# A change to a kernel

A Trainium2 kernel in raw Bass. Each change is traced through the code before it is run; then its result is given, and at the end why.

## The inputs

The reference program's inputs, by name, type and shape:

~~~text
r_ds_input: float32 [2048, 13]
r_sp_input: int32 [2048, 26]
L0_rec_emb_tables: float32 [26, 12500, 32]
L0_rec_lin_tables: float32 [26, 12500, 1]
L0_rec_lin_w: float32 [1, 13]
L0_rec_lin_b: float32 [1]
L0_rec_w1: float32 [256, 45]
L0_rec_b1: float32 [256]
L0_rec_w2: float32 [128, 256]
L0_rec_b2: float32 [128]
L0_rec_fw: float32 [1, 128]
L0_rec_fb: float32 [1]
~~~

## The kernel

This version passes the check below. Parts that the changes do not touch are left out, as marked.

~~~python
import itertools
import concourse.bass as bass
from concourse import mybir
from contextlib import ExitStack
def build_deep_fm(nc, dense_rows, dense_cols, sparse, cols, table, tabs, w1x, w2t, b2c, fwc, linw, out):
    fp32 = mybir.dt.float32
    bf16 = mybir.dt.bfloat16
    fp16 = mybir.dt.float16
    f32r = mybir.dt.float32r
    i32 = mybir.dt.int32
    ALU = mybir.AluOpType
    ACT = mybir.ActivationFunctionType
    AX = mybir.AxisListType
    P = 128
    X, B = w1x.shape[0], dense_rows.shape[1]
    TILES = B // P
    F = sparse.shape[1] // TILES
    CATS = table.shape[0] // F
    W = table.shape[1]
    E = W - 1
    H1 = w1x.shape[1]
    H2 = w2t.shape[1]
    HC = H1 // P
    MMF = tabs.shape[0]
    J, CHUNKS = 14, 7
    CS = J * W
    TW = CHUNKS * CS
    assert tabs.shape[2] == TW
    TB = 4
    N = TB * P
    BLOCKS = TILES // TB
    SUMMED = MMF - 1
    A0, B0 = 2 * TB, TILES - 2
    PEF = [MMF if A0 <= t < A0 + TB or t >= B0 else SUMMED for t in range(TILES)]
    GF = [F - PEF[t] for t in range(TILES)]
    GMAX = max(GF)
    SQ, SUM, BOTH = slice(0, E), slice(E, 2 * E), slice(E, E + W)
    LIN = slice(2 * E, 2 * E + 1)
    X_PAIRS, X_LIN, X_DENSE = slice(0, E), slice(E, W), slice(W, X)
    V = E + W
    D = linw.shape[1]
    RING = 4
    SLOTS = 3 * CHUNKS
    R = MMF * TILES
    FIRST_ACT = 2
    PIECE = [0, 3, 5, CHUNKS]
    PIECES = len(PIECE) - 1
    def casts_until(f, k):
        return CHUNKS * f + (k + 1 if f < MMF - 1 else sum(k >= c for c in PIECE))
    MUL, SHIFT = 293, 12
    assert all(h * MUL >> SHIFT == h // J for h in range(J * CHUNKS))
    JOBS = [(f, b * TB) for f in range(SUMMED) for b in range(BLOCKS)] + [(SUMMED, A0), (SUMMED, B0)]
    NJ = len(JOBS)
    SIZE = [TB] * (NJ - 1) + [2]
    PAIR = [sum(SIZE[:j]) // 2 for j in range(NJ)]
    PAIRS = sum(SIZE) // 2
    CANDS = 3
    DVE_GATES = [3] * (NJ - 4) + [2] * 4
    ACT_GATES = [CHUNKS - n for n in DVE_GATES]
    DVE_UNTIL = [sum(DVE_GATES[:j]) for j in range(NJ + 1)]
    ACT_UNTIL = [sum(ACT_GATES[:j]) for j in range(NJ + 1)]
    FIRST_OF = [min(j for j, (g, t) in enumerate(JOBS) if g == f) for f in range(MMF)]
    SUMMED_OF = [JOBS.index((SUMMED - 1, b * TB)) for b in range(BLOCKS)]
    APART = [t for t in range(TILES) if PEF[t] > SUMMED]
    CHUNK_AT = {(FIRST_OF[f - 1] + c // 2, c % 2): (f, c) for f in range(1, MMF - 1) for c in range(CHUNKS)}
    CASTS = {FIRST_OF[MMF - 2] + g: (MMF - 1, g) for g in range(PIECES)}
    TILE_AT = {2 * t + 2: t for t in range(TILES - 5)}
    TILE_AT[NJ - 7] = TILES - 5
    TILE_IN = {NJ - 4: TILES - 4, NJ - 3: TILES - 3}
    LAST = TILES - 1
    SPLIT = GF[LAST] - 5
    END_PARTS = [range(SPLIT, GF[LAST] - 2), range(GF[LAST] - 2, GF[LAST])]
    def gathered_until(t):
        return 16 * sum(GF[u] for u in range(t % RING, t + 1, RING))
    def codes_until(j):
        return 16 * (j // 3 + (j % 3 > 0))
    TURN, L1A, L1B, L2, L3 = range(5)
    AT = {(0, 6): TURN, (1, 6): L1A, (2, 2): L1B, (3, 0): L2, (3, 5): L3}
    GROUPS = [range(0, TB), range(TB, 2 * TB), range(B0 - 2, B0), range(A0, A0 + TB), range(B0, B0 + 1), range(B0 + 1, TILES)]
    PAIR_G, A_G, E_G, F_G = range(2, 6)
    HIDDEN = {SUMMED_OF[0] + 2: 0, SUMMED_OF[1] + 2: 1}
    AT_A = {(2, 3): TURN, (2, 6): L1A, (3, 1): L1B, (3, 4): L2}
    HALVES = (0, 4)
    AHEAD = 400
    LET_OF = [[30, 30, 30, 440, 40, 40, 40, 340]] + [[135, 101] * TB] * (NJ - 5) + [[175] * 8, [175] * 8, [150] * 8, [280] * 4]
    LET = [0] + list(itertools.accumulate(itertools.chain.from_iterable(LET_OF)))
    assert len(LET) == 1 + sum(SIZE) * len(HALVES)
    assert AHEAD + LET[-1] > 100 * sum(GF)
    def begun_until(n):
        return min(h for h in range(len(LET)) if AHEAD + LET[h] > 100 * n)
    COLS = [slice(g[0] % TB * P, g[-1] % TB * P + P) for g in GROUPS]
    SAMPLES = [slice(g[0] * P, g[-1] * P + P) for g in GROUPS]
    codes_dram = nc.dram_tensor("codes_dram", (R, P), fp16).ap()
    ctx = ExitStack()
    with ctx:
        def sb(name, shape, dt=fp32):
            return ctx.enter_context(nc.sbuf_tensor(name, shape, dt))
        def pb(name, shape, dt=fp32):
            return ctx.enter_context(nc.psum_tensor(name, shape, dt))
        def sem(name):
            return ctx.enter_context(nc.semaphore(name))
        field_base = sb("field_base", [P, F], i32)
        idx_raw = sb("idx_raw", [P, TILES * F], i32)
        idx_wrap = sb("idx_wrap", [P, TILES * F], i32)
        row_idx = sb("row_idx", [P, TILES * F], i32)
        rows = [sb(f"rows{k}", [P, GMAX * W]) for k in range(RING)]
        squares = sb("squares", [P, GMAX * E])
        sums = sb("sums", [P, 2, V])
        end_rows = sb("end_rows", [P, GF[LAST] - SPLIT, V])
        col_raw = sb("col_raw", [R, P], i32)
        col_wrap = sb("col_wrap", [R, P], i32)
        col_hi = sb("col_hi", [R, P], i32)
        col_code = sb("col_code", [R, P], fp16)
        codes = [sb(f"codes{k}", [P, N], fp16) for k in range(3)]
# ... lines 115 to 135 left out
        ident = sb("ident", [P, P])
        ident16 = sb("ident16", [P, P], fp16)
# ... lines 138 to 151 left out
        bank_a = pb("bank_a", [P, N])
        bank_b = pb("bank_b", [P, N])
        end = [cand[(PAIRS + k) % CANDS] for k in range(2)]
        TOTAL = [bank_b, bank_b, bank_b, bank_a, bank_b, bank_b]
        H1A = [bank_b, bank_b, bank_b] + [end[0][:, 0, :]] * 3
        H1B = [bank_b, bank_b, bank_b] + [end[0][:, 1, :]] * 3
        H2P = [bank_b, bank_b, bank_b] + [end[1][:, 0, :]] * 3
        YP = [bank_b, bank_b, bank_b, end[1][:, 1, :], bank_a, bank_a]
        idx_in = sem("idx_in")
        cols_in = sem("cols_in")
        weights_in = sem("weights_in")
        stage_in = sem("stage_in")
        first_in = [sem(f"first_in{c}") for c in range(CHUNKS)]
        codes_out = sem("codes_out")
        codes_in = [sem(f"codes_in{k}") for k in range(3)]
        made_ids = sem("made_ids")
        made_idle = sem("made_idle")
        made_ident = sem("made_ident")
        consts_made = sem("consts_made")
        idx_step = sem("idx_step")
        idx_set = sem("idx_set")
        col_step = sem("col_step")
# ... lines 174 to 179 left out
        key_spread = sem("key_spread")
        key_copied = sem("key_copied")
        distance_made = sem("distance_made")
        dve_gates = sem("dve_gates")
        act_gates = sem("act_gates")
# ... lines 185 to 209 left out
        y_summed = sem("y_summed")
        y_made = sem("y_made")
        stored = [sem(f"stored{k}") for k in range(2)]
        block = ctx.enter_context(nc.Block(no_gpsimd_drain=True))
        @block.sync
        def _(sp):
            sp.dma_start(idx_raw[:, :], sparse).then_inc(idx_in, 16)
            sp.dma_start(col_raw[:, :], cols).then_inc(cols_in, 16)
            for c in range(CHUNKS):
                sp.dma_start(stage[:, c * CS:(c + 1) * CS], tabs[0, :, c * CS:(c + 1) * CS]).then_inc(first_in[c], 16)
            sp.wait_ge(col_step, 8)
            sp.dma_start(codes_dram, col_code[:, :]).then_inc(codes_out, 16)
            sp.dma_start(xT[X_DENSE, :], dense_rows).then_inc(weights_in, 16)
            sp.dma_start(w1_sb[:, :], w1x).then_inc(weights_in, 16)
            sp.dma_start(w2_sb[:, :, :], w2t.rearrange("(c p) n -> p c n", p=P)).then_inc(weights_in, 16)
            sp.dma_start(b2_sb[:, :], b2c).then_inc(weights_in, 16)
            sp.dma_start(fw_sb[:, :], fwc).then_inc(weights_in, 16)
            sp.dma_start(linw_sb[:, :], linw).then_inc(weights_in, 16)
            sp.dma_start(dense_sb[:, :, :].rearrange("p t d -> p (t d)"), dense_cols).then_inc(weights_in, 16)
            sp.wait_ge(codes_out, 16)
            def load_codes(j):
                f, t = JOBS[j]
                src = codes_dram[f * TILES + t:f * TILES + t + SIZE[j], :].rearrange("t p -> (t p)")
                sp.dma_start(codes[j % 3][:, 0:SIZE[j] * P],
                             src.unsqueeze(0).broadcast_to([P, SIZE[j] * P])).then_inc(codes_in[j % 3], 16)
            for j in range(1, 4):
                load_codes(j)
            for f in range(1, MMF):
                sp.wait_ge(low_made, casts_until(f - 1, CHUNKS - 1))
                sp.dma_start(stage[:, :], tabs[f, :, :]).then_inc(stage_in, 16)
                for j in range(FIRST_OF[f - 1] + 4, min(FIRST_OF[f] + 4, NJ)):
                    sp.wait_ge(distance_made, ACT_UNTIL[j - 2])
                    sp.wait_ge(key_copied, j - 3)
                    load_codes(j)
            for m in range(len(GROUPS)):
                sp.wait_ge(y_made, m + 1)
                sp.dma_start(out[SAMPLES[m], :].rearrange("n o -> o n"), y[:, m % 2, COLS[m]]).then_inc(stored[m % 2], 16)
            sp.wait_ge(stored[0], 16 * 3)
            sp.wait_ge(stored[1], 16 * 3)
        @block.gpsimd
        def _(pool):
            pool.iota(field_base[:, :], pattern=[[CATS, F]], base=0, channel_multiplier=0).then_inc(made_ids, 1)
            pool.iota(key_i[:, 0, :], pattern=[[P, CHUNKS]], base=0, channel_multiplier=1).then_inc(made_ids, 1)
            pool.iota(key_i[:, 1, :], pattern=[[-P, CHUNKS]], base=0, channel_multiplier=-1).then_inc(made_ids, 1)
            pool.iota(sub_i[:, :], pattern=[[1, J]], base=0, channel_multiplier=0).then_inc(made_ids, 1)
            pool.memset(ident[:, :], 0.0).then_inc(made_ident, 1)
            pool.wait_ge(made_ident, 1)
            pool.affine_select(out=ident[:, :], in_=ident[:, :], compare_op=ALU.not_equal, fill=1.0,
                               base=0, pattern=[[-1, P]], channel_multiplier=1).then_inc(made_ident, 1)
            for t in range(TILES):
                if t < 2:
                    pool.wait_ge(idx_set, t + 1)
                if t >= RING:
                    pool.wait_ge(reduced, 2 * (t - RING + 1))
                pool.nop(nofuse=True)
                for g in range(GF[t]):
                    n = sum(GF[:t]) + g
                    if begun_until(n) > 0:
                        pool.wait_ge(half_tile_begun, begun_until(n))
                        pool.nop(nofuse=True)
                    at = t * F + F - GF[t] + g
                    to, landed = rows[t % RING][:, g * W:(g + 1) * W], gathered[t % RING]
                    if t == LAST and g >= SPLIT:
                        to, landed = end_rows[:, g - SPLIT, BOTH], gathered_end[g in END_PARTS[1]]
                    pool.indirect_dma_start(
                        out=to, out_offset=None, in_=table[:, :],
                        in_offset=bass.IndirectOffsetOnAxis(ap=row_idx[:, at:at + 1], axis=0),
                    ).then_inc(landed, 16)
        @block.vector
        def _(dve):
            def table_rows(step, t0, t1):
                c = slice(t0 * F, t1 * F)
                nc.vector.tensor_scalar(idx_wrap[:, c], idx_raw[:, c], 0, CATS, ALU.is_lt,
                                        ALU.mult).then_inc(idx_step, 1)
                dve.wait_ge(idx_step, step + 1)
                nc.vector.scalar_tensor_tensor(idx_wrap[:, c], idx_raw[:, c], CATS - 1, idx_wrap[:, c], ALU.min,
                                               ALU.add).then_inc(idx_step, 1)
                dve.wait_ge(idx_step, step + 2)
                nc.vector.scalar_tensor_tensor(
                    row_idx[:, c].rearrange("p (t f) -> p t f", f=F), idx_wrap[:, c].rearrange("p (t f) -> p t f", f=F),
                    0, field_base[:, :].unsqueeze(1).broadcast_to([P, t1 - t0, F]), ALU.max, ALU.add).then_inc(idx_set, 1)
            def find_subs():
                nc.vector.tensor_scalar(sub_hi[:, :].rearrange("p (t f) -> p t f", f=MMF),
                                        idx_wrap[:, :].rearrange("p (t f) -> p t f", f=F)[:, :, 0:MMF], 0, None,
                                        ALU.max).then_inc(sub_step, 1)
                dve.wait_ge(sub_step, 1)
                nc.vector.tensor_scalar(sub_hi[:, :], sub_hi[:, :], 7, None, ALU.arith_shift_right).then_inc(sub_step, 1)
                dve.wait_ge(sub_step, 2)
                nc.vector.tensor_scalar(sub_work[:, :], sub_hi[:, :], MUL, None, ALU.mult).then_inc(sub_step, 1)
                dve.wait_ge(sub_step, 3)
                nc.vector.tensor_scalar(sub_work[:, :], sub_work[:, :], SHIFT, None,
                                        ALU.arith_shift_right).then_inc(sub_step, 1)
                dve.wait_ge(sub_step, 4)
                nc.vector.scalar_tensor_tensor(sub_of[:, :], sub_work[:, :], -J, sub_hi[:, :], ALU.mult,
                                               ALU.add).then_inc(sub_step, 1)
            def make_mask(b):
                t = slice(b * TB, (b + 1) * TB)
                c = slice(b * TB * MMF, (b + 1) * TB * MMF)
                nc.vector.tensor_tensor(mask[:, t, :, :].rearrange("p t f s -> p (t f) s"),
                                        sub_of[:, c].unsqueeze(2).broadcast_to([P, TB * MMF, J]),
                                        sub_id[:, :].unsqueeze(1).broadcast_to([P, TB * MMF, J]),
                                        ALU.is_equal).then_inc(mask_made, 1)
            def make_gates(j, k0, k1):
                if j == 0:
                    dve.wait_ge(key_spread, 1)
                else:
                    dve.wait_ge(key_copied, j)
                for k in range(k0, k1):
                    g = j * CHUNKS + k
                    if g >= SLOTS:
                        dve.wait_ge(gates_used, g - SLOTS + 1)
                    nc.vector.tensor_scalar(gates[:, g % SLOTS, 0:SIZE[j] * P], bank_a[:, 0:SIZE[j] * P], key_of[:, k:k + 1], None,
                                            ALU.is_equal).then_inc(dve_gates, 1)
            def low_piece(f, c0, c1):
                dve.wait_ge(high_made, casts_until(f, c1 - 1))
                nc.vector.tensor_tensor(low[f % 2][:, c0:c1, :].rearrange("p c m -> p (c m)"),
                                        stage[:, c0 * CS:c1 * CS],
                                        high[f % 2][:, c0:c1, :].rearrange("p c m -> p (c m)"),
                                        ALU.subtract).then_inc(low_made, 1)
            def low_chunk(f, c):
                dve.wait_ge(high_shown, (f - 1) * CHUNKS + c + 1)
                nc.vector.tensor_tensor(low[f % 2][:, c, :], stage[:, c * CS:(c + 1) * CS], bank_b[:, 0:CS],
                                        ALU.subtract).then_inc(low_made, 1)
            def pick(j, h):
# ... lines 334 to 342 left out
                nc.vector.tensor_tensor(masked[p % 2][:, :, :].rearrange("p t (s w) -> p t s w", w=W),
                                        cand[p % CANDS][:, :, 0:CS].rearrange("p t (s w) -> p t s w", w=W),
                                        mask[:, t:t + 2, f, :].unsqueeze(3).broadcast_to([P, 2, J, W]),
                                        ALU.mult).then_inc(picked, 1)
                dve.wait_ge(picked, p + 1)
                to = picks[:, t:t + 2, f, :]
# ... lines 349 to 366 left out
            def sum_dense():
                dve.wait_ge(weights_in, 16 * 7)
                nc.vector.tensor_tensor(dense_sb[:, :, :], dense_sb[:, :, :],
                                        linw_sb[:, :].unsqueeze(1).broadcast_to([P, TILES, D]),
                                        ALU.mult).then_inc(dense_summed, 1)
                dve.wait_ge(dense_summed, 1)
                nc.vector.tensor_reduce(dense_lin[:, :], dense_sb[:, :, :], AX.X, ALU.add).then_inc(dense_summed, 1)
            def sum_picks(b, i0, i1, parts):
                c = slice(b * TB + i0, b * TB + i1)
                dve.wait_ge(pick_summed, 2 * (SUMMED_OF[b] + 1))
                dve.wait_ge(reduced, 2 * min(b * TB + TB, B0))
                nc.vector.tensor_reduce(pick_sums[:, c, BOTH], picks[:, c, 0:parts, :].rearrange("p t f w -> p t w f"),
                                        AX.X, ALU.add).then_inc(picks_reduced, 1)
            def add_dense(b, n):
                c = slice(b * TB, (b + 1) * TB)
                dve.wait_ge(dense_summed, 2)
                dve.wait_ge(picks_reduced, n)
                nc.vector.tensor_tensor(pick_sums[:, c, V - 1], pick_sums[:, c, V - 1], dense_lin[:, c],
                                        ALU.add).then_inc(lin_added, 1)
            def sum_pick_squares(b, i0, i1, parts, n):
                c = slice(b * TB + i0, b * TB + i1)
                dve.wait_ge(picks_squared, n)
                nc.vector.tensor_reduce(pick_sums[:, c, SQ], pick_sq[:, c, 0:parts, :].rearrange("p t f e -> p t e f"),
                                        AX.X, ALU.add).then_inc(picks_reduced, 1)
            def sum_rows(t, n, f0, f1, to, to_sq):
                nc.vector.tensor_reduce(to, rows[t % RING][:, f0 * W:f1 * W]
                                        .rearrange("p (f w) -> p w f", w=W), AX.X, ALU.add).then_inc(reduced, 1)
                dve.wait_ge(squared, n + 1)
                nc.vector.tensor_reduce(to_sq, squares[:, f0 * E:f1 * E]
                                        .rearrange("p (f e) -> p e f", e=E), AX.X, ALU.add).then_inc(reduced, 1)
            def sum_tile(t):
                dve.wait_ge(gathered[t % RING], gathered_until(t))
                sum_rows(t, t, 0, GF[t], picks[:, t, SUMMED, :], pick_sq[:, t, SUMMED, :])
            def make_x(m):
                w = COLS[m]
                dve.wait_ge(sums_squared, m + 1)
                nc.vector.tensor_tensor(xT[X_PAIRS, SAMPLES[m]], sum_sq[SUM, w], TOTAL[m][SQ, w], ALU.subtract).then_inc(x_made, 1)
            def copy_lin(m):
                dve.wait_ge(folded, m + 1)
                nc.vector.tensor_copy(xT[X_LIN, SAMPLES[m]], TOTAL[m][LIN, COLS[m]]).then_inc(lin_copied, 1)
            def relu1(m, c):
                w = COLS[m]
                dve.wait_ge(h1_done, m * HC + c + 1)
                nc.vector.tensor_scalar(h1[:, c, w], (H1A, H1B)[c][m][:, w], 0.0, None, ALU.max).then_inc(h1_made[c], 1)
            def add_lin(m):
                w = COLS[m]
                dve.wait_ge(y_done, m + 1)
                dve.wait_ge(lin_copied, m + 1)
                if m >= 2:
                    dve.wait_ge(stored[m % 2], 16 * (m // 2))
                nc.vector.tensor_tensor(y[:, m % 2, w], YP[m][0:1, w], xT[X_LIN, SAMPLES[m]],
                                        ALU.add).then_inc(y_summed, 1)
            nc.vector.memset(idle[:, :], 0.0).then_inc(made_idle, 1)
            dve.wait_ge(idx_in, 16)
            dve.wait_ge(made_ids, 1)
            table_rows(0, 0, 1)
            dve.wait_ge(made_ident, 2)
            nc.vector.tensor_copy(ident16[:, :], ident[:, :]).then_inc(consts_made, 1)
            dve.wait_ge(cols_in, 16)
            nc.vector.tensor_scalar(col_wrap[:, :], col_raw[:, :], 0, CATS, ALU.is_lt, ALU.mult).then_inc(col_step, 1)
            dve.wait_ge(col_step, 1)
            nc.vector.scalar_tensor_tensor(col_wrap[:, :], col_raw[:, :], CATS - 1, col_wrap[:, :], ALU.min,
                                           ALU.add).then_inc(col_step, 1)
            dve.wait_ge(col_step, 2)
            nc.vector.tensor_scalar(col_raw[:, :], col_wrap[:, :], 0, None, ALU.max).then_inc(col_step, 1)
            dve.wait_ge(col_step, 3)
            nc.vector.tensor_scalar(col_hi[:, :], col_raw[:, :], 7, None, ALU.arith_shift_right).then_inc(col_step, 1)
            nc.vector.tensor_scalar(col_wrap[:, :], col_raw[:, :], P - 1, None, ALU.bitwise_and).then_inc(col_step, 1)
            dve.wait_ge(col_step, 5)
            nc.vector.tensor_scalar(col_hi[:, :], col_hi[:, :], MUL, None, ALU.mult).then_inc(col_step, 1)
            dve.wait_ge(col_step, 6)
            nc.vector.tensor_scalar(col_raw[:, :], col_hi[:, :], SHIFT, None, ALU.arith_shift_right).then_inc(col_step, 1)
            dve.wait_ge(col_step, 7)
            nc.vector.scalar_tensor_tensor(col_code[:, :], col_raw[:, :], P, col_wrap[:, :], ALU.mult,
                                           ALU.add).then_inc(col_step, 1)
            dve.wait_ge(made_ids, 4)
            nc.vector.tensor_copy(key_of[:, :], key_i[:, 0, :]).then_inc(consts_made, 1)
            nc.vector.tensor_copy(minus_key[:, :], key_i[:, 1, :]).then_inc(consts_made, 1)
            nc.vector.memset(one[:, :], 1.0).then_inc(consts_made, 1)
            dve.wait_ge(consts_made, 4)
            for k in range(CHUNKS):
                low_piece(0, k, k + 1)
                if k < DVE_GATES[0]:
                    make_gates(0, k, k + 1)
            make_gates(1, 0, DVE_GATES[1])
            table_rows(2, 1, TILES)
            nc.vector.tensor_copy(sub_id[:, :], sub_i[:, :]).then_inc(consts_made, 1)
            find_subs()
            dve.wait_ge(consts_made, 5)
            dve.wait_ge(sub_step, 5)
            make_mask(0)
            for j in range(NJ - 2):
# ... lines 459 to 516 left out
        def _(act):
            def high_piece(f, c0, c1):
                nc.scalar.copy(high[f % 2][:, c0:c1, :].rearrange("p c m -> p (c m)"),
                               stage[:, c0 * CS:c1 * CS]).then_inc(high_made, 1)
            def high_chunk(f, c):
                if c == 0:
                    act.wait_ge(stage_in, 16 * f)
                    if f >= 2:
                        act.wait_ge(gates_used, FIRST_OF[f - 1] * CHUNKS)
                high_piece(f, c, c + 1)
                act.wait_ge(high_made, casts_until(f, c))
                act.wait_ge(low_made, casts_until(f, c) - 1)
                nc.scalar.copy(bank_b[:, 0:CS], high[f % 2][:, c, :]).then_inc(high_shown, 1)
            def copy_keys(j):
                act.wait_ge(codes_in[j % 3], codes_until(j))
                act.wait_ge(dve_gates, DVE_UNTIL[j])
                nc.scalar.copy(bank_a[:, 0:SIZE[j] * P], codes[j % 3][:, 0:SIZE[j] * P]).then_inc(key_copied, 1)
            def measure(j, k):
                c = DVE_GATES[j] + k
                keys = bank_b if j == 0 else codes[j % 3]
                nc.scalar.activation(distance[:, k, 0:SIZE[j] * P], keys[:, 0:SIZE[j] * P], ACT.Square,
                                     bias=minus_key[:, c:c + 1]).then_inc(distance_made, 1)
            def clip(j, k):
                g = j * CHUNKS + DVE_GATES[j] + k
                act.wait_ge(distance_made, ACT_UNTIL[j] + k + 1)
                if g >= SLOTS:
                    act.wait_ge(gates_used, g - SLOTS + 1)
                nc.scalar.activation(gates[:, g % SLOTS, 0:SIZE[j] * P], distance[:, k, 0:SIZE[j] * P], ACT.Relu, bias=one[:, 0:1],
                                     scale=-1.0).then_inc(act_gates, 1)
            def make_gates(j, k0, k1):
                act.wait_ge(act_gates, ACT_UNTIL[j - 1] + min(k1, ACT_GATES[j - 1]))
                for k in range(k0, k1):
                    measure(j, k)
                for k in range(k0, k1):
                    clip(j, k)
            def square_picks(b, i0, i1):
                c = slice(b * TB + i0, b * TB + i1)
                act.wait_ge(pick_summed, 2 * (SUMMED_OF[b] + 1))
                nc.scalar.activation(pick_sq[:, c, 0:SUMMED, :], picks[:, c, 0:SUMMED, 0:E],
                                     ACT.Square).then_inc(picks_squared, 1)
            def square_last(i0, i1):
                act.wait_ge(pick_summed, PAIRS - 3 + i1 // 2 if i1 <= TB else PAIRS - 1 + i1 - TB)
                nc.scalar.activation(last_picks[:, i0:i1, SQ], last_picks[:, i0:i1, SUM],
                                     ACT.Square).then_inc(last_squared, 1)
            def square_rows(t, at, f0, f1):
                if at >= 1:
                    act.wait_ge(reduced, 2 * at)
                nc.scalar.activation(
                    squares[:, f0 * E:f1 * E].rearrange("p (f e) -> p f e", e=E),
                    rows[t % RING][:, f0 * W:f1 * W].rearrange("p (f w) -> p f w", w=W)[:, :, 0:E],
                    ACT.Square).then_inc(squared, 1)
            def square_tile(t):
                act.wait_ge(gathered[t % RING], gathered_until(t))
                square_rows(t, t, 0, GF[t])
            def square_sums(m):
                w = COLS[m]
                act.wait_ge(folded, m + 1)
                if m >= 1:
                    act.wait_ge(x_made, m)
                nc.scalar.activation(sum_sq[SUM, w], TOTAL[m][SUM, w], ACT.Square).then_inc(sums_squared, 1)
                if m < F_G:
                    nc.scalar.copy(xT[X_LIN, SAMPLES[m]], TOTAL[m][LIN, w]).then_inc(lin_copied, 1)
            def relu1(m, c):
                w = COLS[m]
                act.wait_ge(h1_done, m * HC + c + 1)
                nc.scalar.activation(h1[:, c, w], (H1A, H1B)[c][m][:, w], ACT.Relu).then_inc(h1_made[c], 1)
            def relu2(m):
                w = COLS[m]
                act.wait_ge(h2_done, m + 1)
                nc.scalar.activation(h2[:, w], H2P[m][:, w], ACT.Relu, bias=b2_sb[:, 0:1]).then_inc(h2_made, 1)
            def sigmoid(m):
                w = COLS[m]
                act.wait_ge(y_summed, m + 1)
                nc.scalar.activation(y[:, m % 2, w], y[:, m % 2, w], ACT.Sigmoid).then_inc(y_made, 1)
            def square_end(part):
                f = slice(END_PARTS[part][0] - SPLIT, END_PARTS[part][-1] + 1 - SPLIT)
                act.wait_ge(gathered_end[part], 16 * len(END_PARTS[part]))
                nc.scalar.activation(end_rows[:, f, SQ], end_rows[:, f, SUM], ACT.Square).then_inc(end_squared, 1)
            def last_sigmoid(m):
                w = COLS[m]
                act.wait_ge(y_done, m + 1)
                act.wait_ge(stored[m % 2], 16 * (m // 2))
                nc.scalar.activation(y[:, m % 2, w], YP[m][0:1, w], ACT.Sigmoid).then_inc(y_made, 1)
            for c in range(CHUNKS):
                act.wait_ge(first_in[c], 16)
                if c == DVE_GATES[0]:
                    act.wait_ge(consts_made, 4)
                    act.wait_ge(key_spread, 2)
                if c >= DVE_GATES[0]:
                    measure(0, c - DVE_GATES[0])
                high_piece(0, c, c + 1)
                if c >= DVE_GATES[0]:
                    clip(0, c - DVE_GATES[0])
            copy_keys(1)
            make_gates(1, 0, ACT_GATES[1])
            act.wait_ge(weights_in, 16 * 7)
            for j in range(NJ - 2):
                if j in HIDDEN:
                    square_sums(HIDDEN[j])
                copy_keys(j + 2)
# ... lines 617 to 627 left out
                if j in CASTS:
                    f, g = CASTS[j]
                    if g == 0:
                        act.wait_ge(stage_in, 16 * f)
                        if f >= 2:
                            act.wait_ge(gates_used, FIRST_OF[f - 1] * CHUNKS)
                    high_piece(f, PIECE[g], PIECE[g + 1])
                if (j, 1) in CHUNK_AT:
# ... lines 636 to 675 left out
        def _(pe):
            def chunk(j, i, k):
                f = JOBS[j][0]
                g = j * CHUNKS + k
                if i == 0:
                    if k < DVE_GATES[j]:
                        pe.wait_ge(dve_gates, DVE_UNTIL[j] + k + 1)
                    else:
                        pe.wait_ge(act_gates, ACT_UNTIL[j] + (k - DVE_GATES[j]) + 1)
                    if j == FIRST_OF[f] and (f < MMF - 1 or k in PIECE):
                        pe.wait_ge(low_made, casts_until(f, k))
                to = cand[(PAIR[j] + i // 2) % CANDS][:, i % 2, 0:CS]
                gate = gates[:, g % SLOTS, i * P:(i + 1) * P]
                first = nc.tensor.matmul(to, gate, high[f % 2][:, k, :], start=(k == 0), stop=False)
                if k in HALVES:
                    first.then_inc(half_tile_begun, 1)
                last = nc.tensor.matmul(to, gate, low[f % 2][:, k, :], start=False, stop=(k == CHUNKS - 1))
                if i == SIZE[j] - 1:
                    last.then_inc(gates_used, 1)
                elif i == 1 and k == CHUNKS - 1:
                    last.then_inc(half_matched, 1)
                elif j == NJ - 1 and k == CHUNKS - 1:
                    last.then_inc(first_matched, 1)
            def turn(m, t, parts=()):
                last = turn_picks(m, t, not parts and t not in APART)
                if t in APART:
                    last = turn_last_picks(m, t, not parts)
                for at in parts:
                    last = turn_rows(m, t, at, at == parts[-1])
                return last
            def turn_picks(m, t, end_of=False):
                c = slice(t % TB * P, (t % TB + 1) * P)
                return nc.tensor.matmul(TOTAL[m][0:V, c], pick_sums[:, t, :], ident[:, :], start=True, stop=end_of)
            def turn_last_picks(m, t, end_of):
                c = slice(t % TB * P, (t % TB + 1) * P)
                i = APART.index(t)
                pe.wait_ge(last_squared, i // 2 + 1 if i < TB else i - TB + 3)
                return nc.tensor.matmul(TOTAL[m][0:V, c], last_picks[:, i, :], ident[:, :], start=False, stop=end_of)
            def turn_rows(m, t, at, end_of):
                c = slice(t % TB * P, (t % TB + 1) * P)
                pe.wait_ge(reduced, 2 * (B0 + at) + 2)
                return nc.tensor.matmul(TOTAL[m][0:V, c], sums[:, at, :], ident[:, :], start=False, stop=end_of)
            def layer1(m, k):
                w = COLS[m]
                pe.wait_ge(x_made, m + 1)
                if k == 0:
                    pe.wait_ge(lin_copied, m + 1)
                elif H1A[m] is H1B[m]:
                    pe.wait_ge(h1_made[0], m + 1)
                nc.tensor.matmul((H1A, H1B)[k][m][:, w], w1_sb[:, k * P:(k + 1) * P], xT[:, SAMPLES[m]], start=True,
                                 stop=True).then_inc(h1_done, 1)
            def layer2(m):
                w = COLS[m]
                if H1A[m] is H1B[m]:
                    pe.wait_ge(h1_made[1], m + 1)
                for k in range(HC):
                    pe.wait_ge(h1_made[k], m + 1)
                    last = nc.tensor.matmul(H2P[m][:, w], w2_sb[:, k, :], h1[:, k, w], start=(k == 0), stop=(k == HC - 1))
                last.then_inc(h2_done, 1)
            def layer3(m):
                w = COLS[m]
                pe.wait_ge(h2_made, m + 1)
                nc.tensor.matmul(YP[m][0:1, w], fw_sb[:, :], h2[:, w], start=(m < F_G), stop=True).then_inc(y_done, 1)
            def linear(m):
                pe.wait_ge(y_summed, m)
                nc.tensor.matmul(YP[m][0:1, COLS[m]], one[X_LIN, :], xT[X_LIN, SAMPLES[m]], start=True, stop=False)
            def turn_group(m, reductions, dense):
                pe.wait_ge(y_summed, m)
                pe.wait_ge(picks_reduced, reductions)
                pe.wait_ge(lin_added, dense)
                for t in GROUPS[m]:
                    last = turn(m, t)
                last.then_inc(folded, 1)
            spare = cand[(PAIRS - 1) % CANDS][:, 0, :]
            def idle_products(count):
                for n in range(count):
                    nc.tensor.matmul(spare, idle[:, 0:P], idle[:, :], start=True, stop=True)
            pe.wait_ge(made_idle, 1)
            idle_products(14)
            pe.wait_ge(consts_made, 1)
            pe.wait_ge(col_step, 8)
            for bank in (bank_a, bank_b):
                for t in range(TB):
                    last = nc.tensor.matmul(bank[:, t * P:(t + 1) * P], ident16[0:TB, t:t + 1].broadcast_to([TB, P]),
                                            col_code[0:TB, :], start=True, stop=True)
                last.then_inc(key_spread, 1)
            idle_products(2)
            for k in range(CHUNKS):
                for i in range(TB):
                    chunk(0, i, k)
            for j in range(1, NJ - 1):
                for i in range(TB):
                    p = PAIR[j] + i // 2
                    if i % 2 == 0 and p >= CANDS:
                        pe.wait_ge(picked, p - CANDS + 1)
                    for k in range(CHUNKS):
                        chunk(j, i, k)
                        if j in HIDDEN and (i, k) in AT:
                            m, step = HIDDEN[j], AT[i, k]
                            if step == TURN:
                                pe.wait_ge(weights_in, 16 * 7)
                                pe.wait_ge(w1_scaled, 1)
                                turn_group(m, 2 * m + 2, m + 1)
                            elif step == L2:
# ... lines 780 to 792 left out
            j = NJ - 1
            pe.wait_ge(picked, PAIRS - CANDS)
            for k in range(2):
                chunk(j, 0, k)
            layer3(PAIR_G)
            pe.wait_ge(dve_gates, DVE_UNTIL[NJ])
            for t in GROUPS[A_G][:2]:
                turn(A_G, t)
# ... lines 801 to 828 left out
            for part in range(2):
                pe.wait_ge(end_squared, part + 1)
                for g in END_PARTS[part]:
                    last = nc.tensor.matmul(TOTAL[F_G][0:V, COLS[F_G]], end_rows[:, g - SPLIT, :], ident[:, :],
                                            start=False, stop=(g == GF[LAST] - 1))
            last.then_inc(folded, 1)
            layer3(E_G)
            idle_products(1)
# ... lines 837 to 842 left out
def kernel(r_ds_input, r_sp_input, L0_rec_emb_tables, L0_rec_lin_tables, L0_rec_lin_w, L0_rec_lin_b,
# ... lines 844 to 847 left out
    ds, sp, emb, lin, lin_w, lin_b, w1, b1, w2, b2, fw, fb = (np.asarray(a) for a in (
        r_ds_input, r_sp_input, L0_rec_emb_tables, L0_rec_lin_tables, L0_rec_lin_w, L0_rec_lin_b,
        L0_rec_w1, L0_rec_b1, L0_rec_w2, L0_rec_b2, L0_rec_fw, L0_rec_fb))
    B = sp.shape[0]
    F, C, E = emb.shape
    H1, H2 = w1.shape[0], w2.shape[0]
    P, M = 128, 8
    J, CHUNKS = 14, 7
    zero = np.zeros((1, H1), w1.dtype)
    both = np.concatenate([emb, lin], axis=2)
    def by_lo(a):
        m, c, w = a.shape
        a = np.concatenate([a, np.zeros((m, CHUNKS * J * P - c, w), a.dtype)], axis=1)
        return np.ascontiguousarray(a.reshape(m, CHUNKS, J, P, w).transpose(0, 3, 1, 2, 4)).reshape(m, P, CHUNKS * J * w)
    arrays = {
        "dense_rows": np.concatenate([np.ascontiguousarray(ds.T), np.ones((1, B), ds.dtype)], axis=0),
        "dense_cols": np.ascontiguousarray(np.concatenate([ds, np.ones((B, 2), ds.dtype)], axis=1)
                                           .reshape(B // P, P, -1).transpose(1, 0, 2)).reshape(P, -1),
        "sparse": np.ascontiguousarray(sp.reshape(B // P, P, F).transpose(1, 0, 2)).reshape(P, (B // P) * F),
        "cols": np.ascontiguousarray(sp[:, :M].T).reshape(M * (B // P), P),
        "table": both.reshape(F * C, E + 1),
        "tabs": by_lo(both[:M]),
        "w1x": np.concatenate([w1.T[:E], zero, w1.T[E:], b1.reshape(1, H1)], axis=0),
        "w2t": np.ascontiguousarray(w2.T),
        "b2c": b2.reshape(H2, 1),
# ... lines 873 to 877 left out
    aps = [nc.dram_tensor(n, a.shape, mybir.dt.from_np(a.dtype), kind="ExternalInput").ap()
           for n, a in arrays.items()]
    out = nc.dram_tensor("out", (ds.shape[0], 1), mybir.dt.float32, kind="ExternalOutput").ap()
# ... lines 881 to 883 left out
~~~

## The check

Each version is built for the chip and then run in the instruction-level simulator with its race detector on. The run must end, and the outputs must be finite and agree with the reference within bounds. A version can fail by a data race, a semaphore race, a deadlock, NaN or inf, wrong values, a read of memory that it has not written, or a refusal by the build. The simulator fills memory that was never written with NaN and refuses most reads of bytes that still belong to an earlier tile. The race detector takes semaphore waits and drains, with what follows from them, as order. Queue order serves between TensorE's matmuls and transposes, except in the row-tile case below; on another engine it does not order a compute instruction's write after an earlier compute instruction's read, whatever the distance. It also counts as data races, when nothing orders them, two engines on one PSUM bank and 32-partition quadrant, reads included; two matmuls from different row tiles of one tiling mode into one bank and quadrant; and two Pool instructions in which different Q7 cores both read or both write the same 16 partitions, the cores being counted from each operand's start partition. A wait on an engine's compute instruction covers its earlier compute instructions. Most reads of SBUF or PSUM bytes last written under another tensor's name are refused, padding included.

## Change 1, to the kernel above

~~~diff
--- before.py
+++ after.py
@@ -2,7 +2,7 @@
 import concourse.bass as bass
 from concourse import mybir
 from contextlib import ExitStack
-def build_deep_fm(nc, dense_rows, dense_cols, sparse, cols, table, tabs, w1x, w2t, b2c, fwc, linw, out):
+def build_deep_fm(nc, dense_rows, dense_cols, first, sparse, cols, table, tabs, w1x, w2t, b2c, fwc, linw, out):
     fp32 = mybir.dt.float32
     bf16 = mybir.dt.bfloat16
     fp16 = mybir.dt.float16
@@ -55,7 +55,7 @@
     PAIR = [sum(SIZE[:j]) // 2 for j in range(NJ)]
     PAIRS = sum(SIZE) // 2
     CANDS = 3
-    DVE_GATES = [3] * (NJ - 4) + [2] * 4
+    DVE_GATES = [3, 2, 2] + [3] * (NJ - 7) + [2] * 4
     ACT_GATES = [CHUNKS - n for n in DVE_GATES]
     DVE_UNTIL = [sum(DVE_GATES[:j]) for j in range(NJ + 1)]
     ACT_UNTIL = [sum(ACT_GATES[:j]) for j in range(NJ + 1)]
@@ -73,7 +73,7 @@
     def gathered_until(t):
         return 16 * sum(GF[u] for u in range(t % RING, t + 1, RING))
     def codes_until(j):
-        return 16 * (j // 3 + (j % 3 > 0))
+        return 16 * (j // 3 + (j % 3 == 2))
     TURN, L1A, L1B, L2, L3 = range(5)
     AT = {(0, 6): TURN, (1, 6): L1A, (2, 2): L1B, (3, 0): L2, (3, 5): L3}
     GROUPS = [range(0, TB), range(TB, 2 * TB), range(B0 - 2, B0), range(A0, A0 + TB), range(B0, B0 + 1), range(B0 + 1, TILES)]
@@ -100,6 +100,12 @@
         def sem(name):
             return ctx.enter_context(nc.semaphore(name))
         field_base = sb("field_base", [P, F], i32)
+        first_raw = sb("first_raw", [P, F + TILES], i32)
+        first_wrap = sb("first_wrap", [P, F + TILES], i32)
+        key_cat = sb("key_cat", [P, TILES], i32)
+        key_hi = sb("key_hi", [P, TILES], i32)
+        key_lo = sb("key_lo", [P, TILES], i32)
+        key_code = sb("key_code", [P, TILES], fp16)
         idx_raw = sb("idx_raw", [P, TILES * F], i32)
         idx_wrap = sb("idx_wrap", [P, TILES * F], i32)
         row_idx = sb("row_idx", [P, TILES * F], i32)
@@ -157,6 +163,8 @@
         H1B = [bank_b, bank_b, bank_b] + [end[0][:, 1, :]] * 3
         H2P = [bank_b, bank_b, bank_b] + [end[1][:, 0, :]] * 3
         YP = [bank_b, bank_b, bank_b, end[1][:, 1, :], bank_a, bank_a]
+        first_idx_in = sem("first_idx_in")
+        key_step = sem("key_step")
         idx_in = sem("idx_in")
         cols_in = sem("cols_in")
         weights_in = sem("weights_in")
@@ -213,12 +221,12 @@
         block = ctx.enter_context(nc.Block(no_gpsimd_drain=True))
         @block.sync
         def _(sp):
-            sp.dma_start(idx_raw[:, :], sparse).then_inc(idx_in, 16)
-            sp.dma_start(col_raw[:, :], cols).then_inc(cols_in, 16)
+            sp.dma_start(first_raw[:, :], first).then_inc(first_idx_in, 16)
             for c in range(CHUNKS):
                 sp.dma_start(stage[:, c * CS:(c + 1) * CS], tabs[0, :, c * CS:(c + 1) * CS]).then_inc(first_in[c], 16)
-            sp.wait_ge(col_step, 8)
-            sp.dma_start(codes_dram, col_code[:, :]).then_inc(codes_out, 16)
+                if c == 0:
+                    sp.dma_start(col_raw[:, :], cols).then_inc(cols_in, 16)
+            sp.dma_start(idx_raw[:, :], sparse).then_inc(idx_in, 16)
             sp.dma_start(xT[X_DENSE, :], dense_rows).then_inc(weights_in, 16)
             sp.dma_start(w1_sb[:, :], w1x).then_inc(weights_in, 16)
             sp.dma_start(w2_sb[:, :, :], w2t.rearrange("(c p) n -> p c n", p=P)).then_inc(weights_in, 16)
@@ -226,20 +234,23 @@
             sp.dma_start(fw_sb[:, :], fwc).then_inc(weights_in, 16)
             sp.dma_start(linw_sb[:, :], linw).then_inc(weights_in, 16)
             sp.dma_start(dense_sb[:, :, :].rearrange("p t d -> p (t d)"), dense_cols).then_inc(weights_in, 16)
+            sp.wait_ge(col_step, 8)
+            sp.dma_start(codes_dram, col_code[:, :]).then_inc(codes_out, 16)
             sp.wait_ge(codes_out, 16)
             def load_codes(j):
                 f, t = JOBS[j]
                 src = codes_dram[f * TILES + t:f * TILES + t + SIZE[j], :].rearrange("t p -> (t p)")
                 sp.dma_start(codes[j % 3][:, 0:SIZE[j] * P],
                              src.unsqueeze(0).broadcast_to([P, SIZE[j] * P])).then_inc(codes_in[j % 3], 16)
-            for j in range(1, 4):
+            for j in range(2, 4):
                 load_codes(j)
             for f in range(1, MMF):
                 sp.wait_ge(low_made, casts_until(f - 1, CHUNKS - 1))
                 sp.dma_start(stage[:, :], tabs[f, :, :]).then_inc(stage_in, 16)
                 for j in range(FIRST_OF[f - 1] + 4, min(FIRST_OF[f] + 4, NJ)):
                     sp.wait_ge(distance_made, ACT_UNTIL[j - 2])
-                    sp.wait_ge(key_copied, j - 3)
+                    if j > 4:
+                        sp.wait_ge(key_copied, j - 4)
                     load_codes(j)
             for m in range(len(GROUPS)):
                 sp.wait_ge(y_made, m + 1)
@@ -277,17 +288,54 @@
                     ).then_inc(landed, 16)
         @block.vector
         def _(dve):
-            def table_rows(step, t0, t1):
-                c = slice(t0 * F, t1 * F)
-                nc.vector.tensor_scalar(idx_wrap[:, c], idx_raw[:, c], 0, CATS, ALU.is_lt,
-                                        ALU.mult).then_inc(idx_step, 1)
-                dve.wait_ge(idx_step, step + 1)
-                nc.vector.scalar_tensor_tensor(idx_wrap[:, c], idx_raw[:, c], CATS - 1, idx_wrap[:, c], ALU.min,
+            def first_rows():
+                nc.vector.tensor_scalar(first_wrap[:, :], first_raw[:, :], 0, CATS, ALU.is_lt, ALU.mult).then_inc(key_step, 1)
+                dve.wait_ge(key_step, 1)
+                nc.vector.scalar_tensor_tensor(first_wrap[:, :], first_raw[:, :], CATS - 1, first_wrap[:, :], ALU.min,
+                                               ALU.add).then_inc(key_step, 1)
+                dve.wait_ge(key_step, 2)
+                nc.vector.scalar_tensor_tensor(row_idx[:, 0:F], first_wrap[:, 0:F], 0, field_base[:, :], ALU.max,
+                                               ALU.add).then_inc(idx_set, 1)
+                nc.vector.tensor_scalar(key_cat[:, :], first_wrap[:, F:], 0, None, ALU.max).then_inc(key_step, 1)
+                dve.wait_ge(key_step, 3)
+                nc.vector.tensor_scalar(key_hi[:, :], key_cat[:, :], 7, None, ALU.arith_shift_right).then_inc(key_step, 1)
+                nc.vector.tensor_scalar(key_lo[:, :], key_cat[:, :], P - 1, None, ALU.bitwise_and).then_inc(key_step, 1)
+                dve.wait_ge(key_step, 5)
+                nc.vector.tensor_scalar(key_hi[:, :], key_hi[:, :], MUL, None, ALU.mult).then_inc(key_step, 1)
+                dve.wait_ge(key_step, 6)
+                nc.vector.tensor_scalar(key_cat[:, :], key_hi[:, :], SHIFT, None, ALU.arith_shift_right).then_inc(key_step, 1)
+                dve.wait_ge(key_step, 7)
+                nc.vector.scalar_tensor_tensor(key_code[:, :], key_cat[:, :], P, key_lo[:, :], ALU.mult,
+                                               ALU.add).then_inc(key_step, 1)
+            def other_rows():
+                nc.vector.tensor_scalar(idx_wrap[:, :], idx_raw[:, :], 0, CATS, ALU.is_lt, ALU.mult).then_inc(idx_step, 1)
+                dve.wait_ge(idx_step, 1)
+                nc.vector.scalar_tensor_tensor(idx_wrap[:, :], idx_raw[:, :], CATS - 1, idx_wrap[:, :], ALU.min,
                                                ALU.add).then_inc(idx_step, 1)
-                dve.wait_ge(idx_step, step + 2)
+                dve.wait_ge(idx_step, 2)
                 nc.vector.scalar_tensor_tensor(
-                    row_idx[:, c].rearrange("p (t f) -> p t f", f=F), idx_wrap[:, c].rearrange("p (t f) -> p t f", f=F),
-                    0, field_base[:, :].unsqueeze(1).broadcast_to([P, t1 - t0, F]), ALU.max, ALU.add).then_inc(idx_set, 1)
+                    row_idx[:, F:].rearrange("p (t f) -> p t f", f=F), idx_wrap[:, F:].rearrange("p (t f) -> p t f", f=F),
+                    0, field_base[:, :].unsqueeze(1).broadcast_to([P, TILES - 1, F]), ALU.max, ALU.add).then_inc(idx_set, 1)
+            def find_codes(part):
+                if part == 0:
+                    dve.wait_ge(cols_in, 16)
+                    nc.vector.tensor_scalar(col_wrap[:, :], col_raw[:, :], 0, CATS, ALU.is_lt, ALU.mult).then_inc(col_step, 1)
+                    dve.wait_ge(col_step, 1)
+                    nc.vector.scalar_tensor_tensor(col_wrap[:, :], col_raw[:, :], CATS - 1, col_wrap[:, :], ALU.min,
+                                                   ALU.add).then_inc(col_step, 1)
+                    dve.wait_ge(col_step, 2)
+                    nc.vector.tensor_scalar(col_raw[:, :], col_wrap[:, :], 0, None, ALU.max).then_inc(col_step, 1)
+                    dve.wait_ge(col_step, 3)
+                    nc.vector.tensor_scalar(col_hi[:, :], col_raw[:, :], 7, None, ALU.arith_shift_right).then_inc(col_step, 1)
+                else:
+                    nc.vector.tensor_scalar(col_wrap[:, :], col_raw[:, :], P - 1, None, ALU.bitwise_and).then_inc(col_step, 1)
+                    dve.wait_ge(col_step, 5)
+                    nc.vector.tensor_scalar(col_hi[:, :], col_hi[:, :], MUL, None, ALU.mult).then_inc(col_step, 1)
+                    dve.wait_ge(col_step, 6)
+                    nc.vector.tensor_scalar(col_raw[:, :], col_hi[:, :], SHIFT, None, ALU.arith_shift_right).then_inc(col_step, 1)
+                    dve.wait_ge(col_step, 7)
+                    nc.vector.scalar_tensor_tensor(col_code[:, :], col_raw[:, :], P, col_wrap[:, :], ALU.mult,
+                                                   ALU.add).then_inc(col_step, 1)
             def find_subs():
                 nc.vector.tensor_scalar(sub_hi[:, :].rearrange("p (t f) -> p t f", f=MMF),
                                         idx_wrap[:, :].rearrange("p (t f) -> p t f", f=F)[:, :, 0:MMF], 0, None,
@@ -310,10 +358,10 @@
                                         sub_id[:, :].unsqueeze(1).broadcast_to([P, TB * MMF, J]),
                                         ALU.is_equal).then_inc(mask_made, 1)
             def make_gates(j, k0, k1):
-                if j == 0:
-                    dve.wait_ge(key_spread, 1)
+                if j < 2:
+                    dve.wait_ge(key_spread, 2 * j + 1)
                 else:
-                    dve.wait_ge(key_copied, j)
+                    dve.wait_ge(key_copied, j - 1)
                 for k in range(k0, k1):
                     g = j * CHUNKS + k
                     if g >= SLOTS:
@@ -417,39 +465,24 @@
                 nc.vector.tensor_tensor(y[:, m % 2, w], YP[m][0:1, w], xT[X_LIN, SAMPLES[m]],
                                         ALU.add).then_inc(y_summed, 1)
             nc.vector.memset(idle[:, :], 0.0).then_inc(made_idle, 1)
-            dve.wait_ge(idx_in, 16)
-            dve.wait_ge(made_ids, 1)
-            table_rows(0, 0, 1)
-            dve.wait_ge(made_ident, 2)
-            nc.vector.tensor_copy(ident16[:, :], ident[:, :]).then_inc(consts_made, 1)
-            dve.wait_ge(cols_in, 16)
-            nc.vector.tensor_scalar(col_wrap[:, :], col_raw[:, :], 0, CATS, ALU.is_lt, ALU.mult).then_inc(col_step, 1)
-            dve.wait_ge(col_step, 1)
-            nc.vector.scalar_tensor_tensor(col_wrap[:, :], col_raw[:, :], CATS - 1, col_wrap[:, :], ALU.min,
-                                           ALU.add).then_inc(col_step, 1)
-            dve.wait_ge(col_step, 2)
-            nc.vector.tensor_scalar(col_raw[:, :], col_wrap[:, :], 0, None, ALU.max).then_inc(col_step, 1)
-            dve.wait_ge(col_step, 3)
-            nc.vector.tensor_scalar(col_hi[:, :], col_raw[:, :], 7, None, ALU.arith_shift_right).then_inc(col_step, 1)
-            nc.vector.tensor_scalar(col_wrap[:, :], col_raw[:, :], P - 1, None, ALU.bitwise_and).then_inc(col_step, 1)
-            dve.wait_ge(col_step, 5)
-            nc.vector.tensor_scalar(col_hi[:, :], col_hi[:, :], MUL, None, ALU.mult).then_inc(col_step, 1)
-            dve.wait_ge(col_step, 6)
-            nc.vector.tensor_scalar(col_raw[:, :], col_hi[:, :], SHIFT, None, ALU.arith_shift_right).then_inc(col_step, 1)
-            dve.wait_ge(col_step, 7)
-            nc.vector.scalar_tensor_tensor(col_code[:, :], col_raw[:, :], P, col_wrap[:, :], ALU.mult,
-                                           ALU.add).then_inc(col_step, 1)
             dve.wait_ge(made_ids, 4)
             nc.vector.tensor_copy(key_of[:, :], key_i[:, 0, :]).then_inc(consts_made, 1)
             nc.vector.tensor_copy(minus_key[:, :], key_i[:, 1, :]).then_inc(consts_made, 1)
             nc.vector.memset(one[:, :], 1.0).then_inc(consts_made, 1)
+            dve.wait_ge(made_ident, 2)
+            nc.vector.tensor_copy(ident16[:, :], ident[:, :]).then_inc(consts_made, 1)
+            dve.wait_ge(first_idx_in, 16)
+            first_rows()
             dve.wait_ge(consts_made, 4)
             for k in range(CHUNKS):
                 low_piece(0, k, k + 1)
                 if k < DVE_GATES[0]:
                     make_gates(0, k, k + 1)
+                elif k < DVE_GATES[0] + 2:
+                    find_codes(k - DVE_GATES[0])
             make_gates(1, 0, DVE_GATES[1])
-            table_rows(2, 1, TILES)
+            dve.wait_ge(idx_in, 16)
+            other_rows()
             nc.vector.tensor_copy(sub_id[:, :], sub_i[:, :]).then_inc(consts_made, 1)
             find_subs()
             dve.wait_ge(consts_made, 5)
@@ -533,7 +566,7 @@
                 nc.scalar.copy(bank_a[:, 0:SIZE[j] * P], codes[j % 3][:, 0:SIZE[j] * P]).then_inc(key_copied, 1)
             def measure(j, k):
                 c = DVE_GATES[j] + k
-                keys = bank_b if j == 0 else codes[j % 3]
+                keys = bank_b if j < 2 else codes[j % 3]
                 nc.scalar.activation(distance[:, k, 0:SIZE[j] * P], keys[:, 0:SIZE[j] * P], ACT.Square,
                                      bias=minus_key[:, c:c + 1]).then_inc(distance_made, 1)
             def clip(j, k):
@@ -607,7 +640,7 @@
                 high_piece(0, c, c + 1)
                 if c >= DVE_GATES[0]:
                     clip(0, c - DVE_GATES[0])
-            copy_keys(1)
+            act.wait_ge(key_spread, 4)
             make_gates(1, 0, ACT_GATES[1])
             act.wait_ge(weights_in, 16 * 7)
             for j in range(NJ - 2):
@@ -751,18 +784,26 @@
                 for n in range(count):
                     nc.tensor.matmul(spare, idle[:, 0:P], idle[:, :], start=True, stop=True)
             pe.wait_ge(made_idle, 1)
-            idle_products(14)
-            pe.wait_ge(consts_made, 1)
-            pe.wait_ge(col_step, 8)
-            for bank in (bank_a, bank_b):
+            idle_products(7)
+            def spread_keys(j, bank):
                 for t in range(TB):
-                    last = nc.tensor.matmul(bank[:, t * P:(t + 1) * P], ident16[0:TB, t:t + 1].broadcast_to([TB, P]),
-                                            col_code[0:TB, :], start=True, stop=True)
+                    last = nc.tensor.matmul(bank[:, t * P:(t + 1) * P],
+                                            key_code[:, j * TB + t:j * TB + t + 1].broadcast_to([P, P]), ident16[:, :],
+                                            start=True, stop=True)
                 last.then_inc(key_spread, 1)
+            pe.wait_ge(consts_made, 4)
+            pe.wait_ge(key_step, 8)
+            spread_keys(0, bank_a)
+            spread_keys(0, bank_b)
             idle_products(2)
             for k in range(CHUNKS):
                 for i in range(TB):
                     chunk(0, i, k)
+                if k == DVE_GATES[0]:
+                    pe.wait_ge(dve_gates, DVE_UNTIL[1])
+                    spread_keys(1, bank_a)
+                    pe.wait_ge(distance_made, ACT_UNTIL[1])
+                    spread_keys(1, bank_b)
             for j in range(1, NJ - 1):
                 for i in range(TB):
                     p = PAIR[j] + i // 2
@@ -863,6 +904,7 @@
         "dense_rows": np.concatenate([np.ascontiguousarray(ds.T), np.ones((1, B), ds.dtype)], axis=0),
         "dense_cols": np.ascontiguousarray(np.concatenate([ds, np.ones((B, 2), ds.dtype)], axis=1)
                                            .reshape(B // P, P, -1).transpose(1, 0, 2)).reshape(P, -1),
+        "first": np.concatenate([sp[:P], np.ascontiguousarray(sp[:, 0].reshape(B // P, P).T)], axis=1),
         "sparse": np.ascontiguousarray(sp.reshape(B // P, P, F).transpose(1, 0, 2)).reshape(P, (B // P) * F),
         "cols": np.ascontiguousarray(sp[:, :M].T).reshape(M * (B // P), P),
         "table": both.reshape(F * C, E + 1),
~~~

### Trace

1. The hunks in order.
- Signature: input `first` is added between `dense_cols` and `sparse`.
- `DVE_GATES` becomes `[3, 2, 2] + [3] * (NJ - 7) + [2] * 4`; `ACT_GATES` and the running sums follow.
- `codes_until` becomes `16 * (j // 3 + (j % 3 == 2))`.
- Six SBUF tensors (`first_raw`, `first_wrap`, `key_cat`, `key_hi`, `key_lo`, `key_code`) and semaphores `first_idx_in`, `key_step` are new.
- SP queue: loads reordered, the code store moved after the weights, job 1's code load gone, the `key_copied` threshold lowered by one.
- DVE: `first_rows`, `other_rows`, `find_codes` replace `table_rows` and inline code; the `make_gates` waits change; constants are made in another order.
- ACT: job 1 measures from `bank_b`; `copy_keys(1)` goes, with a wait on `key_spread` 4 in its place.
- PE: `spread_keys` uses `key_code` and `ident16`, and runs again inside job 0.
- Host: the array "first".

2. Sizes. `GROUPS` must cover every tile: 0-3, 4-7, B0-2 to B0-1, 8-11, B0, B0+1. That gives TILES = 16 and B0 = 14. `R = MMF * TILES` is a partition count, and the host's `M` is 8, so R = 128. SUMMED = 7, BLOCKS = 4, NJ = 30. The new list has 3 + 23 + 4 = 30 entries. `SIZE` sums to 29*4 + 2 = 118, so PAIRS = 59. The dictionary puts "first" third, matching the parameter order; the line with the call is left out.

3. `first` is `[128, F + 16]`: the rows of tile 0, then field 0 with sample t*128+p at [p, t]. The DMA fills all of `first_raw`; DVE waits `first_idx_in` 16. `first_wrap` is whole after `key_step` 2, with a wait on 1 between the two steps. `row_idx[:, 0:F]` adds `field_base`, covered by `made_ids` 4 earlier on DVE.

4. `key_step` counts: wrap 1, sum 2, `key_cat` 3, `key_hi` 4, `key_lo` 5, product 6, shift into `key_cat` 7, `key_code` 8. The shift overwrites `key_cat` after a wait for 5, so both readers have finished. Each read of a fresh result has a wait before it; the Trainium skill's VectorE page says that DRAIN does not make a same-engine read-after-write safe. All 128 x 16 of `key_code` are written. Values are chunk*128 + lo, at most 895, exact in fp16.

5. Does the new spread put out the right keys? Stationary `key_code[:, c].broadcast_to([P, P])`, moving `ident16`: out[m, n] = sum over k of key[k]*I[k, n] = key[n]. Every partition gets the key of sample n, as a gate needs. For j = 1 the columns are 4 to 7, and JOBS[1] is (0, 4). Both operands are fp16 in SBUF, output fp32 of 128 columns. PE waits `consts_made` 4 and `key_step` 8 first. `ident16` is now the fourth `consts_made` increment, and the raised threshold is present. ACT's `consts_made` 4 still covers `minus_key` and `one`.

6. Can PE overwrite `bank_a` while DVE still reads job 0's keys? At k = 3 PE runs `pe.wait_ge(dve_gates, DVE_UNTIL[1])` = 3, and DVE has exactly three gates in job 0. Only then comes `spread_keys(1, bank_a)`, and DVE's job 1 waits `key_spread` 2*1+1 = 3. Bank and quadrant sharing is ordered both ways.

7. The same for `bank_b`: `pe.wait_ge(distance_made, ACT_UNTIL[1])` = 4 covers the four ACT reads of job 0. ACT waits `key_spread` 4 before `measure(1, ...)`. While PE writes `bank_b`, DVE may be reading `bank_a`, a different bank. The open accumulation groups of job 0 sit in `cand`, so `start=True` in `bank_a` or `bank_b` clears bits only there, as the zero region is one bank.

8. Can the PE wait inside job 0 deadlock? ACT reaches measure(0, 3) at c = 6, needing `first_in[6]` and, once, `key_spread` 2, both independent of the blocked PE. `clip` of job 0 has g at most 6, below SLOTS = 21. DVE's `low_piece` needs only ACT casts; `find_codes` needs `cols_in`, whose DMA is issued without a wait. The wait on `idx_in` comes after `make_gates(1)`, but that DMA is also issued without a wait. All waits advance.

9. ACT later writes both banks. `copy_keys(2)` writes `bank_a` after `dve_gates` DVE_UNTIL[2] = 5, so jobs 0 and 1 have been read, and through `key_spread` 3 the PE write precedes too. `high_chunk` writes `bank_b` after ACT's own reads in job 1; queue order would not serve there. But `clip(1, 4)` waits `distance_made` ACT_UNTIL[1]+5 = 9, all of job 1's measures. That closes the write-after-read.

10. `key_copied` now counts from job 2: `copy_keys(j)` gives j - 1. DVE waits j - 1 for j >= 2: matches. SP overwrites `codes[j % 3]` last used by job j - 3, whose copy is count j - 4, and `distance_made` ACT_UNTIL[j - 2] covers its measures. Job 4 fills `codes[1]`, never filled before, so no copy is needed; job 5 waits for 1; job 29 waits for 25 of 28. Left-out lines of the loops might hold another `key_copied` wait; not shown.

11. `codes_until` by hand: j = 2 gives 16 (first load of slot 2), 3 gives 16, 4 gives 16, 5 gives 32, 6 and 7 give 32, 29 gives 16*(9+1) = 160, and slot 2 has had jobs 2, 5, ..., 29, ten loads. Each slot has one load in flight: the next waits for the copy of the earlier.

12. `ACT_GATES[1]` and `[2]` are 5. Does `distance` have a fifth slot? Its declaration is left out, but the last four jobs already used k = 4. The write for job 1 waits act_gates 0 + min(5, 4) = 4, its own clips of job 0. For job 2 the bound is 4 + 5 = 9 when the call asks for all five. Slot 4 is next written in job 26, long after a wait past job 2's clips. The call for jobs 2 on is in partly left-out lines.

13. `other_rows` writes all of `idx_wrap`, so `find_subs` reads bytes written there, after `idx_step` 2. `row_idx[:, F:]` has 15*F columns, matching TILES - 1, and is disjoint from tile 0's gather offsets. `idx_set` reaches 2, which Pool's t = 1 awaits.

14. `find_codes`: `col_step` 1 to 4 in part 0, 5 to 8 in part 1, with the old waits kept. `col_raw` is overwritten only after waits for 5 and 6, past both its readers. SP still waits `col_step` 8, then `codes_out` 16, before reading `codes_dram`. The moved store delays nothing on which `col_step` rests, so no cycle appears. The new SBUF comes to some hundreds of bytes per partition.

15. Weighing: no printed line gives a fault. The riskiest new access is the second PE write of `bank_b` in the middle of job 0; `pe.wait_ge(distance_made, ACT_UNTIL[1])` and `act.wait_ge(key_spread, 4)` close it. What remains is the left-out loop bodies. The forecast is a pass.

Verdict before the run: it passes the check (chance of passing: 90 in 100).

### Result

The version passed the check. It also gave the right result on a Trainium2 chip.

## Why change 1 passed

A near version failed with a data race:

~~~text
PsumBankConflict: PSUM bank conflict (core 0): Activation READ(bank_a) and the earlier DVE READ(bank_a) both use PSUM bank 6, partitions 0-31, and nothing orders them: the earlier instruction is DVE instruction #34 and engine Activation is only synchronized with DVE instructions through #21.
[cut]
~~~

From that version to this one:

~~~diff
--- before.py
+++ after.py
@@ -567,5 +567,5 @@
             def measure(j, k):
                 c = DVE_GATES[j] + k
-                keys = bank_b if j == 0 else bank_a if j == 1 else codes[j % 3]
+                keys = bank_b if j < 2 else codes[j % 3]
                 nc.scalar.activation(distance[:, k, 0:SIZE[j] * P], keys[:, 0:SIZE[j] * P], ACT.Square,
                                      bias=minus_key[:, c:c + 1]).then_inc(distance_made, 1)
@@ -641,5 +641,5 @@
                 if c >= DVE_GATES[0]:
                     clip(0, c - DVE_GATES[0])
-            act.wait_ge(key_spread, 3)
+            act.wait_ge(key_spread, 4)
             make_gates(1, 0, ACT_GATES[1])
             act.wait_ge(weights_in, 16 * 7)
@@ -803,4 +803,6 @@
                     pe.wait_ge(dve_gates, DVE_UNTIL[1])
                     spread_keys(1, bank_a)
+                    pe.wait_ge(distance_made, ACT_UNTIL[1])
+                    spread_keys(1, bank_b)
             for j in range(1, NJ - 1):
                 for i in range(TB):
~~~

The easiest place to break was job 1's keys. DVE's `make_gates(1, ...)` reads `bank_a`, while ACT's `measure(1, k)` reads the same keys with nothing ordering the two engines. `keys = bank_b if j < 2 else codes[j % 3]` keeps them in different banks.

The near version had `bank_a if j == 1` and `act.wait_ge(key_spread, 3)`. Its message names Activation READ(bank_a) against DVE READ(bank_a), bank 6, partitions 0-31. Counted from 1 in the printed DVE code, leaving out the waits, DVE instruction #34 is the second of job 1's two gates, and #21 is the `low_piece` of chunk 3, for which PE waited before `spread_keys(1, bank_a)`.

The rule comes from the message, and the Trainium skill's PSUM page agrees: two engines on one bank and 32-partition quadrant collide, reads included, and hardware does not arbitrate.

The second copy must itself be ordered. `pe.wait_ge(distance_made, ACT_UNTIL[1])`, which is 4, finishes ACT's job 0 reads of `bank_b` before `spread_keys(1, bank_b)`. `act.wait_ge(key_spread, 4)` holds job 1's measures until that write is done. Likewise `pe.wait_ge(dve_gates, DVE_UNTIL[1])`, which is 3, guards `bank_a`.

The trace in hindsight. The forecast was right. Steps 6 and 7 decided it, with step 15 naming the new `bank_b` write; step 7 put DVE's reads in another bank, though no step set ACT's and DVE's job 1 reads side by side, which is the near version's fault.

Step 14 is false in "`col_raw` is overwritten only after waits for 5 and 6": its first overwrite is the `col_step` 3 instruction, after waits for 1 and 2; the second gives 7 after 5 and 6. Both are ordered.

Steps 2, 10 and 12 left doubts on the hidden call, other `key_copied` waits and `distance`'s fifth slot; the pass settles them for the checker. Step 14's space figure guessed F.

To carry over. When two engines are made to take the same keys straight from PSUM, check whether anything orders their reads; if not, order them with a wait or give each its own bank, and each bank's rewrite must be ordered after that bank's earlier readers, as the waits do here.
